# A change to a kernel

A Trainium2 kernel in Tile. Each change is traced through the code before it is run; then its result is given, and at the end why.

## The reference

~~~python
import numpy as np
import jax
import jax.numpy as jnp
def _softmax(x, axis=-1):
    return jax.nn.softmax(x, axis=axis)
def _gelu(x):
    return jax.nn.gelu(x, approximate=True)
def _silu(x):
    return jax.nn.silu(x)
def _sigmoid(x):
    return jax.nn.sigmoid(x)
def _layernorm(x, axis=-1, eps=1e-05):
    m = jnp.mean(x, axis=axis, keepdims=True)
    v = jnp.var(x, axis=axis, keepdims=True)
    return (x - m) / jnp.sqrt(v + eps)
def _scatter_add(tgt, idx, src, axis=0):
    return tgt.at[idx].add(src)
def _segment_sum(src, seg, n):
    return jax.ops.segment_sum(src, seg, n)
kernel_name = 'mk_cond_resid_d1_seqx_r2_4806c4'
def setup_inputs(seed: int=0):
    np.random.seed(seed)
    _w = jnp.asarray
    def _rec_inputs():
        import jax
        import jax.numpy as jnp
        _rk = jax.random.key(seed)
        x = 0.000341 + 1 * jax.random.normal(jax.random.fold_in(_rk, 1), (4, 1024, 512), jnp.float32)
        _lenS = 1024 - jax.random.randint(jax.random.fold_in(_rk, 7), (4,), 0, max(1, 1024 // 4) + 1, jnp.int32)
        _lenS2 = 1024 - jax.random.randint(jax.random.fold_in(_rk, 8), (4,), 0, max(1, 1024 // 4) + 1, jnp.int32)
        cond_512 = -0.003599 + 1.01223 * jax.random.normal(jax.random.fold_in(_rk, 11), (4, 256), jnp.float32)
        return (x, cond_512)
    x, cond_512 = _rec_inputs()
    def _L0_cond_setup():
        import jax, jax.numpy as jnp
        import numpy as np
        B, L, D = (8, 1024, 512)
        key = jax.random.key(seed)
        k0, k1, k2, k3 = jax.random.split(key, 4)
        hidden0 = jax.random.normal(k0, (B, D // 2), dtype=jnp.float32)
        hidden1 = jax.random.normal(k1, (B, D // 2), dtype=jnp.float32)
        x = jax.random.normal(k2, (B, L, D), dtype=jnp.float32)
        W = jax.random.normal(k3, (3 * D, D), dtype=jnp.float32) * (1.0 / np.sqrt(3 * D))
        b = jnp.zeros((D,), dtype=jnp.float32)
        return {'hidden0': hidden0, 'hidden1': hidden1, 'x': x, 'W': W, 'b': b}
    _L0_cond_all = _L0_cond_setup()
    _L0_cond_in = {k: v for k, v in _L0_cond_all.items() if k in ('W', 'b')}
    del _L0_cond_all
    return {'x': x, 'cond_512': cond_512, 'L0_cond_W': _L0_cond_in['W'], 'L0_cond_b': _L0_cond_in['b']}
def reference(x, cond_512, L0_cond_W, L0_cond_b):
    import jax
    import jax.numpy as jnp
    def _L0_cond_ref(hidden0, hidden1, x, W, b):
        import jax, jax.numpy as jnp
        import numpy as np
        B, L, D = (8, 1024, 512)
        hidden = jnp.concatenate([hidden0, hidden1], axis=-1)
        x_mean = jnp.mean(x, axis=1, keepdims=True)
        ones_L = jnp.ones((1, L, 1), dtype=x.dtype)
        fused = jnp.concatenate([x, x_mean * ones_L, hidden[:, None, :] * ones_L], axis=-1)
        relation = jax.nn.relu(jnp.einsum('bld,do->blo', fused, W) + b)
        return relation
    x = x + _L0_cond_ref(cond_512, cond_512, x, L0_cond_W, L0_cond_b)
    return x
_drawn_inputs = setup_inputs
def setup_inputs(seed=0):
    import zlib
    import numpy as np
    out = dict(_drawn_inputs(seed))
    spreads = {'L0_cond_b': (0.0, 0.1)}
    factors = {}
    for name, (base, spread) in spreads.items():
        noise = np.random.default_rng([zlib.crc32(name.encode()), seed]).standard_normal(out[name].shape)
        drawn = base * np.exp(spread * noise) if base else spread * noise
        out[name] = jnp.asarray(drawn.astype(out[name].dtype))
    for name, factor in factors.items():
        out[name] = (out[name] * factor).astype(out[name].dtype)
    return out
~~~

## The kernel

This version passes the check below.

~~~python
from contextlib import ExitStack
import concourse.bass as bass
import concourse.tile as tile
from concourse import mybir
from concourse.masks import make_identity
from concourse._compat import with_exitstack
F32 = mybir.dt.float32
F32R = mybir.dt.float32r
BF16 = mybir.dt.bfloat16
AF = mybir.ActivationFunctionType
ALU = mybir.AluOpType
AX = mybir.AxisListType
PSUM = bass.MemoryType.PSUM
N_WARM = 11
@with_exitstack
def kernel_body(
    ctx: ExitStack,
    tc: tile.TileContext,
    x: bass.AP,
    cond: bass.AP,
    W: bass.AP,
    b: bass.AP,
    out: bass.AP,
):
    nc = tc.nc
    B, L, D = x.shape
    H = cond.shape[1]
    P = 128
    Q = 32
    NQ = P // Q
    J = D // P
    KH = H // P
    T = 512
    NB = T // Q
    GR = L // T
    NG = B * GR
    HT = T // 2
    HB = NB // 2
    NZ = 6
    LEAD = 11
    const = ctx.enter_context(tc.tile_pool(name="const", bufs=1))
    zpool = ctx.enter_context(tc.tile_pool(name="zpool", bufs=NZ))
    spool = ctx.enter_context(tc.tile_pool(name="spool", bufs=J + LEAD))
    small = ctx.enter_context(tc.tile_pool(name="small", bufs=2))
    rpool = ctx.enter_context(tc.tile_pool(name="rpool", bufs=4))
    opool = ctx.enter_context(tc.tile_pool(name="opool", bufs=2))
    ps_o = ctx.enter_context(tc.tile_pool(name="ps_o", bufs=6, space=PSUM))
    ps_x = ctx.enter_context(tc.tile_pool(name="ps_x", bufs=2, space=PSUM))
    ctx.enter_context(tc.manual_schedule())
    xv = x.rearrange("r (g n t) (i d) -> (r g) i t n d", t=Q, n=NB, i=NQ)
    ov = out.rearrange("r (g n t) (i d) -> (r g) i t n d", t=Q, n=NB, i=NQ)
    Wv = W.rearrange("(s i j a) o -> s i a j o", i=NQ, j=J, a=Q)
    def quarter(i):
        return slice(i * Q, (i + 1) * Q)
    ident = const.tile([P, P], F32, name="ident")
    make_identity(nc, ident)
    zs = {}
    def load_x(g, n0=0, n1=NB, engines=(nc.sync,) * 4):
        if g not in zs:
            zs[g] = zpool.tile([P, NB, P], F32, tag="z", name=f"z{g}")
        for i in range(NQ):
            engines[i].dma_start(out=zs[g][quarter(i), n0:n1], in_=xv[g, i, :, n0:n1])
    def load_w(w, s, j0=0, j1=J, engines=(nc.sync,) * 4):
        for i in range(NQ):
            engines[i].dma_start(out=w[quarter(i), j0:j1], in_=Wv[s, i, :, j0:j1])
    both = (nc.sync, nc.sync, nc.scalar, nc.scalar)
    w_x = const.tile([P, J, D], F32, name="w_x")
    w_mean = const.tile([P, J, D], F32, name="w_mean")
    load_x(0, 0, HB, both)
    load_w(w_x, 0, 0, J // 2, both)
    load_w(w_x, 0, J // 2, J)
    c_sb = const.tile([B, H], F32, name="c_sb")
    nc.gpsimd.dma_start(out=c_sb, in_=cond)
    bT = const.tile([P, J], F32, name="bT")
    for i in range(NQ):
        nc.gpsimd.dma_start(
            out=bT[quarter(i)], in_=b.rearrange("(i j a) -> i a j", i=NQ, j=J)[i]
        )
    load_x(0, HB, NB)
    load_x(1)
    load_w(w_mean, 1)
    w_cond = const.tile([P, 2, KH * D], F32, name="w_cond")
    nc.sync.dma_start(
        out=w_cond.rearrange("p s (h o) -> p s h o", h=KH),
        in_=W[2 * D : 3 * D].rearrange("(s h p) o -> p s h o", p=P, h=KH),
    )
    for g in range(2, NZ):
        load_x(g)
    warm = const.tile([P, T], BF16, name="warm")
    nc.vector.memset(warm, 0.0)
    ones = const.tile([P, 1], F32, name="ones")
    nc.vector.memset(ones, 1.0)
    table_warm = const.tile([P, 1], F32, name="table_warm")
    nc.scalar.activation(table_warm, ones, AF.Relu)
    pw = ps_x.tile([P, T], F32, tag="aux", name="pw")
    pt = pw[:, : KH * B].rearrange("p (h b) -> p h b", h=KH)
    cT = const.tile([P, KH, B], F32, name="cT")
    def warm_up(n):
        for _ in range(n):
            nc.tensor.matmul(
                pw[:, KH * B :], lhsT=warm[:, :P], rhs=warm[:, KH * B :], start=True, stop=True
            )
    warm_up(N_WARM - 4)
    for h in range(KH):
        nc.tensor.matmul(
            pt[:, h, :], lhsT=c_sb[:, h * P : (h + 1) * P], rhs=ident[:B, :B],
            start=True, stop=True,
        )
    warm_up(4)
    quarters = const.tile([P, NQ, Q], F32, name="quarters")
    w_hi = const.tile([P, J, D], F32R, name="w_hi")
    w_lo = const.tile([P, J, D], F32R, name="w_lo")
    def given(t):
        return t.rearrange("p (i c a) -> p c i a", i=NQ, c=J)
    def reordered(t):
        return t.rearrange("p (c i a) -> p c i a", c=J, i=NQ)
    def split_w_hi(eng, j):
        out_, in_ = reordered(w_hi[:, j, :]), given(w_x[:, j, :])
        if eng is nc.scalar:
            eng.activation(out_, in_, AF.Copy)
        else:
            eng.tensor_copy(out_, in_)
    def split_w_lo(eng, j):
        eng.tensor_tensor(
            reordered(w_lo[:, j, :]),
            given(w_x[:, j, :]),
            reordered(w_hi[:, j, :].bitcast(F32)),
            ALU.subtract,
        )
    xT, hi, lo = {}, {}, {}
    NS = GR + 1
    sums = const.tile([P, B, J, NS], F32, name="sums")
    nc.gpsimd.memset(sums, 0.0)
    def prep_tiles(g):
        hi[g], lo[g] = [], []
    def turn(g, j, t0=0, t1=T):
        if not t0:
            if g > 1:
                xT[g, j] = ps_x.tile([P, T], F32, tag="aux", name=f"xT{g}_{j}")
            elif not j:
                first = opool.tile([P, J, T], F32, tag="o", name=f"xT{g}")
                for k in range(J):
                    xT[g, k] = first[:, k, :]
            hi[g].append(spool.tile([P, T], F32R, tag="hi", name=f"hi{g}_{j}"))
            lo[g].append(spool.tile([P, T], F32R, tag="lo", name=f"lo{g}_{j}"))
        nc.vector.transpose(
            xT[g, j][:, t0:t1].rearrange("p (n t) -> p n t", t=Q),
            zs[g][:, t0 // Q : t1 // Q, j * Q : (j + 1) * Q],
        )
    def split_hi(g, j, t0=0, t1=T):
        r, s = divmod(g, GR)
        if t0:
            s = NS - 1
        nc.scalar.activation(
            hi[g][j][:, t0:t1], xT[g, j][:, t0:t1], AF.Copy,
            accum_out=sums[:, r, j, s : s + 1],
        )
    def split_lo(g, j, t0=0, t1=T):
        nc.vector.tensor_tensor(
            lo[g][j][:, t0:t1], xT[g, j][:, t0:t1], hi[g][j][:, t0:t1].bitcast(F32),
            ALU.subtract,
        )
    wc = const.tile([P, KH * D], F32, name="wc")
    parts, totals = {}, {}
    def cond_weights(eng):
        eng.tensor_tensor(wc, w_cond[:, 0, :], w_cond[:, 1, :], ALU.add)
    def weigh_cond(r):
        terms = parts[r]
        for k in range(KH):
            nc.scalar.activation(
                terms[:, J + k, :], wc[:, k * D : (k + 1) * D], AF.Copy,
                scale=cT[:, k, r : r + 1],
            )
    def total(r):
        tot = small.tile([P, J], F32, tag="tot", name=f"tot{r}")
        nc.vector.tensor_reduce(tot, sums[:, r], AX.X, ALU.add)
        nc.vector.tensor_scalar(tot, tot, 1.0 / L, None, ALU.mult)
        totals[r] = tot
    def weigh_mean(r):
        parts[r] = small.tile([P, J + KH, D], F32, tag="terms", bufs=1, name=f"terms{r}")
        for j in range(J):
            nc.scalar.activation(
                parts[r][:, j, :], w_mean[:, j, :], AF.Copy, scale=totals[r][:, j : j + 1]
            )
    def add_up(r, eng):
        t = parts[r]
        eng.tensor_tensor(t[:, 0:2, :], t[:, 0:2, :], t[:, 2:4, :], ALU.add)
        eng.tensor_tensor(t[:, 0, :], t[:, 0, :], t[:, 1, :], ALU.add)
        for k in range(KH):
            eng.tensor_tensor(t[:, 0, :], t[:, 0, :], t[:, J + k, :], ALU.add)
    def add_partitions(r):
        terms = parts[r]
        turned = terms[:, 1, :]
        nc.vector.transpose(turned, terms[:, 0, :])
        s = small.tile([P, D // Q], F32, tag="s", name=f"s{r}")
        nc.vector.tensor_reduce(s, turned.rearrange("p (k a) -> p k a", a=Q), AX.X, ALU.add)
        parts[r] = s
    biases = {}
    def bias_term(r):
        pb = ps_x.tile([P, NQ, J], F32, tag="aux", name=f"pb{r}")
        nc.tensor.matmul(
            pb.rearrange("p i c -> p (i c)"), lhsT=quarters.rearrange("p i a -> p (i a)"),
            rhs=parts.pop(r), start=True, stop=True,
        )
        t = small.tile([P, J], F32, tag="bias", name=f"bias{r}")
        for i in range(NQ):
            q = quarter(i)
            nc.vector.tensor_tensor(t[q], pb[q, i, :], bT[q], ALU.add)
        biases[r] = t
    def bank(g, c):
        return ps_o.tile([P, T], F32, tag="po", name=f"po{g}_{c}")
    def passes(g):
        return ((w_hi, hi[g]), (w_lo, hi[g]), (w_hi, lo[g]))
    def product(po, g, c, t0=0, t1=T):
        n = 0
        for w, v in passes(g):
            for j in range(J):
                nc.tensor.matmul(
                    po[:, t0:t1], lhsT=w[:, j, c * P : (c + 1) * P], rhs=v[j][:, t0:t1],
                    start=(n == 0), stop=(n == 3 * J - 1),
                )
                n += 1
    def product_in_order(pos, order, t0, t1):
        for n, (w, v, j) in enumerate(order):
            for c in range(J):
                nc.tensor.matmul(
                    pos[c][:, t0:t1], lhsT=w[:, j, c * P : (c + 1) * P], rhs=v[j][:, t0:t1],
                    start=(n == 0), stop=(n == len(order) - 1),
                )
    outs, ys = {}, {}
    def keep(g, c, po):
        y = rpool.tile([P, T], F32, tag="kept", name=f"kept{g}_{c}")
        nc.scalar.activation(y, po, AF.Copy)
        return y
    def relu(g, c, po, t0=0, t1=T):
        y = rpool.tile([P, T], F32, tag="y", name=f"y{g}_{c}_{t0}")
        nc.scalar.activation(
            y[:, t0:t1], po[:, t0:t1], AF.Relu, bias=biases[g // GR][:, c : c + 1]
        )
        ys[g, c, t0] = y
    def turn_back(g, c, t0=0, t1=T):
        if g not in outs:
            outs[g] = opool.tile([P, NB, P], F32, tag="o", name=f"o{g}")
        nc.vector.transpose(
            outs[g][:, t0 // Q : t1 // Q, c * Q : (c + 1) * Q],
            ys.pop((g, c, t0))[:, t0:t1].rearrange("p (n t) -> p n t", t=Q),
        )
    def add_x(eng, g, n0, n1, c=None):
        d = slice(0, P) if c is None else slice(c * Q, (c + 1) * Q)
        o = outs[g][:, n0:n1, d]
        eng.tensor_tensor(o, o, zs[g][:, n0:n1, d], ALU.add)
    def store(g, n0=0, n1=NB, engines=(nc.sync,) * 4):
        for i in range(NQ):
            engines[i].dma_start(out=ov[g, i, :, n0:n1], in_=outs[g][quarter(i), n0:n1])
    prep_tiles(0)
    prep_tiles(1)
    for j in range(J):
        turn(0, j, 0, HT)
        split_hi(0, j, 0, HT)
    split_w_hi(nc.vector, 0)
    split_w_hi(nc.scalar, 1)
    split_lo(0, 0, 0, HT)
    split_lo(0, 1, 0, HT)
    split_w_hi(nc.vector, 3)
    split_w_hi(nc.scalar, 2)
    split_lo(0, 2, 0, HT)
    split_lo(0, 3, 0, HT)
    for j in range(J):
        split_w_lo(nc.vector if j < J // 2 else nc.gpsimd, j)
    for j in range(J):
        turn(0, j, HT, T)
        split_hi(0, j, HT, T)
    for j in range(J):
        split_lo(0, j, HT, T)
    nc.vector.tensor_copy(cT, pt)
    pos = [bank(0, c) for c in range(J)]
    product_in_order(
        pos,
        [(w_hi, hi[0], 0), (w_hi, hi[0], 1), (w_hi, lo[0], 0), (w_hi, lo[0], 1)]
        + [(w_hi, hi[0], 3), (w_hi, hi[0], 2), (w_hi, lo[0], 3), (w_hi, lo[0], 2)]
        + [(w_lo, hi[0], j) for j in range(J)],
        0, HT,
    )
    for j in range(J):
        turn(1, j)
        split_hi(1, j)
    split_lo(1, 0)
    total(0)
    for j in range(1, J):
        split_lo(1, j)
    delta = small.tile([P, Q], F32, tag="delta", bufs=1, name="delta")
    nc.vector.tensor_reduce(
        delta, ident.rearrange("p (i a) -> p a i", i=NQ), AX.X, ALU.add
    )
    nc.vector.tensor_copy(quarters, delta.unsqueeze(1).to_broadcast([P, NQ, Q]))
    product_in_order(pos, [(w, v, j) for w, v in passes(0) for j in range(J)], HT, T)
    cond_weights(nc.vector)
    weigh_mean(0)
    kept = [keep(0, c, pos[c]) for c in range(J)]
    weigh_cond(0)
    add_up(0, nc.gpsimd)
    waiting = [(0, c, kept[c]) for c in range(J)]
    in_sbuf = {(0, c) for c in range(J)}
    ready, turned = [], []
    todo = [(g, j) for g in range(2, NG) for j in range(J)]
    at = {2 * J - 1: [lambda: add_partitions(0), lambda: bias_term(0)]}
    def split_turned(step):
        while turned:
            g, j = turned.pop(0)
            split_lo(g, j)
            if g % GR == GR - 1:
                r = g // GR
                if j == J - 1:
                    total(r)
                    weigh_mean(r)
                    weigh_cond(r)
                    add_up(r, nc.gpsimd)
                    at[step + 5] = [lambda: add_partitions(r), lambda: bias_term(r)]
    def turn_back_ready():
        while ready:
            g, c = ready.pop(0)
            turn_back(g, c)
            if c == J - 1:
                add_x(nc.gpsimd, g, 0, HB)
                add_x(nc.gpsimd, g, HB, NB)
                store(g)
                if g + NZ < NG:
                    load_x(g + NZ)
    for g in range(1, NG - 1):
        for c in range(J):
            step = g * J + c
            po = bank(g, c)
            product(po, g, c)
            fresh = []
            while waiting and waiting[0][0] // GR in biases and len(fresh) < 2:
                g1, c1, po1 = waiting.pop(0)
                relu(g1, c1, po1)
                fresh.append((g1, c1))
            new = 0
            while todo and new < 2 and todo[0][0] * J + todo[0][1] <= step + LEAD:
                g1, c1 = todo.pop(0)
                if c1 == 0:
                    prep_tiles(g1)
                turn(g1, c1)
                split_hi(g1, c1)
                split_turned(step)
                turned.append((g1, c1))
                new += 1
            if not new:
                split_turned(step)
            if step in at:
                split_turned(step)
            for f in at.pop(step, []):
                f()
            turn_back_ready()
            ready += fresh
            held = [n for n, (g1, c1, po1) in enumerate(waiting) if not (g1, c1) in in_sbuf]
            if len(held) > 4:
                g1, c1, po1 = waiting[held[0]]
                waiting[held[0]] = (g1, c1, keep(g1, c1, po1))
                in_sbuf.add((g1, c1))
            waiting.append((g, c, po))
    g = NG - 1
    for t0 in (0, HT):
        n0, n1 = t0 // Q, (t0 + HT) // Q
        for c in range(J):
            po = bank(g, c)
            product(po, g, c, t0, t0 + HT)
            turn_back_ready()
            for f in at.pop(g * J + c, []) if not t0 else []:
                f()
            while waiting:
                g1, c1, po1 = waiting.pop(0)
                relu(g1, c1, po1)
                turn_back_ready()
                ready.append((g1, c1))
            turn_back_ready()
            relu(g, c, po, t0, t0 + HT)
            turn_back(g, c, t0, t0 + HT)
            add_x(nc.vector if t0 and c == J - 1 else nc.gpsimd, g, n0, n1, c)
        store(g, n0, n1, (nc.sync, nc.sync, nc.sync, nc.gpsimd) if t0 else (nc.sync,) * 4)
_INS = ["x", "cond_512", "L0_cond_W", "L0_cond_b"]
_OUTS = [((4, 1024, 512), "float32")]
def kernel(**inputs):
    import numpy as _np
    import concourse.bacc as _bacc
    import concourse.tile as _tile
    from concourse import mybir as _mybir
    from concourse.bass_utils import run_bass_kernel_spmd as _run
    nc = _bacc.Bacc("TRN2", target_bir_lowering=False, num_devices=1)
    arrays, args = {}, []
    for name in _INS:
        a = _np.ascontiguousarray(inputs[name])
        arrays[f"in_{name}_dram"] = a
        args.append(nc.dram_tensor(f"in_{name}_dram", a.shape, _mybir.dt.from_np(a.dtype), kind="ExternalInput").ap())
    for i, (shape, dtype) in enumerate(_OUTS):
        dt = _mybir.dt.from_np(_np.dtype(dtype))
        args.append(nc.dram_tensor(f"out_{i}_dram", shape, dt, kind="ExternalOutput").ap())
    with _tile.TileContext(nc) as tc:
        kernel_body(tc, *args)
    r = _run(nc, [arrays], core_ids=[0])
    return r.results[0]["out_0_dram"]
~~~

## The check

Each version is built for the chip and then run in the instruction-level simulator with its race detector on. The run must end, and the outputs must be finite and agree with the reference within bounds. A version can fail by a data race, a semaphore race, a deadlock, NaN or inf, wrong values, a read of memory that it has not written, or a refusal by the build. The simulator fills memory that was never written with NaN and refuses most reads of bytes that still belong to an earlier tile. Tile gives a tile its slot at its first write; tiles of one tag take their slots in the order in which the code first writes them, while other ready work may be reordered; a deadlock over slots is found when the kernel is built. The race detector takes semaphore waits and drains, with what follows from them, as order. Queue order serves between TensorE's matmuls and transposes, except in the row-tile case below; on another engine it does not order a compute instruction's write after an earlier compute instruction's read, whatever the distance. It also counts as data races, when nothing orders them, two engines on one PSUM bank and 32-partition quadrant, reads included; two matmuls from different row tiles of one tiling mode into one bank and quadrant; and two Pool instructions in which different Q7 cores both read or both write the same 16 partitions, the cores being counted from each operand's start partition. A wait on an engine's compute instruction covers its earlier compute instructions. Most reads of SBUF or PSUM bytes last written under another tensor's name are refused, padding included.

## Change 1, to the kernel above

~~~diff
--- before.py
+++ after.py
@@ -39,11 +39,12 @@
     NZ = 6
     LEAD = 11
     const = ctx.enter_context(tc.tile_pool(name="const", bufs=1))
+    wpool = ctx.enter_context(tc.tile_pool(name="wpool", bufs=1))
     zpool = ctx.enter_context(tc.tile_pool(name="zpool", bufs=NZ))
-    spool = ctx.enter_context(tc.tile_pool(name="spool", bufs=J + LEAD))
+    spool = ctx.enter_context(tc.tile_pool(name="spool", bufs=J + LEAD + 2))
     small = ctx.enter_context(tc.tile_pool(name="small", bufs=2))
     rpool = ctx.enter_context(tc.tile_pool(name="rpool", bufs=4))
-    opool = ctx.enter_context(tc.tile_pool(name="opool", bufs=2))
+    opool = ctx.enter_context(tc.tile_pool(name="opool", bufs=3))
     ps_o = ctx.enter_context(tc.tile_pool(name="ps_o", bufs=6, space=PSUM))
     ps_x = ctx.enter_context(tc.tile_pool(name="ps_x", bufs=2, space=PSUM))
     ctx.enter_context(tc.manual_schedule())
@@ -64,7 +65,7 @@
         for i in range(NQ):
             engines[i].dma_start(out=w[quarter(i), j0:j1], in_=Wv[s, i, :, j0:j1])
     both = (nc.sync, nc.sync, nc.scalar, nc.scalar)
-    w_x = const.tile([P, J, D], F32, name="w_x")
+    w_x = wpool.tile([P, J, D], F32, tag="w", name="w_x")
     w_mean = const.tile([P, J, D], F32, name="w_mean")
     load_x(0, 0, HB, both)
     load_w(w_x, 0, 0, J // 2, both)
@@ -79,13 +80,6 @@
     load_x(0, HB, NB)
     load_x(1)
     load_w(w_mean, 1)
-    w_cond = const.tile([P, 2, KH * D], F32, name="w_cond")
-    nc.sync.dma_start(
-        out=w_cond.rearrange("p s (h o) -> p s h o", h=KH),
-        in_=W[2 * D : 3 * D].rearrange("(s h p) o -> p s h o", p=P, h=KH),
-    )
-    for g in range(2, NZ):
-        load_x(g)
     warm = const.tile([P, T], BF16, name="warm")
     nc.vector.memset(warm, 0.0)
     ones = const.tile([P, 1], F32, name="ones")
@@ -165,7 +159,8 @@
     def cond_weights(eng):
         eng.tensor_tensor(wc, w_cond[:, 0, :], w_cond[:, 1, :], ALU.add)
     def weigh_cond(r):
-        terms = parts[r]
+        terms = small.tile([P, J + KH, D], F32, tag="terms", bufs=1, name=f"terms{r}")
+        parts[r] = terms
         for k in range(KH):
             nc.scalar.activation(
                 terms[:, J + k, :], wc[:, k * D : (k + 1) * D], AF.Copy,
@@ -176,9 +171,8 @@
         nc.vector.tensor_reduce(tot, sums[:, r], AX.X, ALU.add)
         nc.vector.tensor_scalar(tot, tot, 1.0 / L, None, ALU.mult)
         totals[r] = tot
-    def weigh_mean(r):
-        parts[r] = small.tile([P, J + KH, D], F32, tag="terms", bufs=1, name=f"terms{r}")
-        for j in range(J):
+    def weigh_mean(r, j0=0, j1=J):
+        for j in range(j0, j1):
             nc.scalar.activation(
                 parts[r][:, j, :], w_mean[:, j, :], AF.Copy, scale=totals[r][:, j : j + 1]
             )
@@ -228,10 +222,6 @@
                     start=(n == 0), stop=(n == len(order) - 1),
                 )
     outs, ys = {}, {}
-    def keep(g, c, po):
-        y = rpool.tile([P, T], F32, tag="kept", name=f"kept{g}_{c}")
-        nc.scalar.activation(y, po, AF.Copy)
-        return y
     def relu(g, c, po, t0=0, t1=T):
         y = rpool.tile([P, T], F32, tag="y", name=f"y{g}_{c}_{t0}")
         nc.scalar.activation(
@@ -267,6 +257,13 @@
     split_lo(0, 3, 0, HT)
     for j in range(J):
         split_w_lo(nc.vector if j < J // 2 else nc.gpsimd, j)
+    w_cond = wpool.tile([P, 2, KH * D], F32, tag="w", name="w_cond")
+    nc.sync.dma_start(
+        out=w_cond.rearrange("p s (h o) -> p s h o", h=KH),
+        in_=W[2 * D : 3 * D].rearrange("(s h p) o -> p s h o", p=P, h=KH),
+    )
+    for g in range(2, NZ):
+        load_x(g)
     for j in range(J):
         turn(0, j, HT, T)
         split_hi(0, j, HT, T)
@@ -295,33 +292,37 @@
     nc.vector.tensor_copy(quarters, delta.unsqueeze(1).to_broadcast([P, NQ, Q]))
     product_in_order(pos, [(w, v, j) for w, v in passes(0) for j in range(J)], HT, T)
     cond_weights(nc.vector)
+    kept = opool.tile([P, J, T], F32, tag="o", name="kept")
+    for c in range(J):
+        nc.scalar.activation(kept[:, c, :], pos[c], AF.Copy)
+    weigh_cond(0)
     weigh_mean(0)
-    kept = [keep(0, c, pos[c]) for c in range(J)]
-    weigh_cond(0)
     add_up(0, nc.gpsimd)
-    waiting = [(0, c, kept[c]) for c in range(J)]
-    in_sbuf = {(0, c) for c in range(J)}
+    waiting = [(0, c, kept[:, c, :]) for c in range(J)]
     ready, turned = [], []
     todo = [(g, j) for g in range(2, NG) for j in range(J)]
-    at = {2 * J - 1: [lambda: add_partitions(0), lambda: bias_term(0)]}
+    at = {2 * J - 2: [lambda: add_partitions(0)], 2 * J - 1: [lambda: bias_term(0)]}
     def split_turned(step):
         while turned:
             g, j = turned.pop(0)
             split_lo(g, j)
             if g % GR == GR - 1:
                 r = g // GR
-                if j == J - 1:
+                if j == 1:
+                    weigh_cond(r)
+                elif j == J - 1:
                     total(r)
-                    weigh_mean(r)
-                    weigh_cond(r)
-                    add_up(r, nc.gpsimd)
+                    weigh_mean(r, 0, J // 2)
+                    at[step + 1] = [
+                        lambda: weigh_mean(r, J // 2, J), lambda: add_up(r, nc.gpsimd)
+                    ]
                     at[step + 5] = [lambda: add_partitions(r), lambda: bias_term(r)]
     def turn_back_ready():
         while ready:
             g, c = ready.pop(0)
             turn_back(g, c)
             if c == J - 1:
-                add_x(nc.gpsimd, g, 0, HB)
+                add_x(nc.gpsimd if g % GR else nc.vector, g, 0, HB)
                 add_x(nc.gpsimd, g, HB, NB)
                 store(g)
                 if g + NZ < NG:
@@ -354,11 +355,6 @@
                 f()
             turn_back_ready()
             ready += fresh
-            held = [n for n, (g1, c1, po1) in enumerate(waiting) if not (g1, c1) in in_sbuf]
-            if len(held) > 4:
-                g1, c1, po1 = waiting[held[0]]
-                waiting[held[0]] = (g1, c1, keep(g1, c1, po1))
-                in_sbuf.add((g1, c1))
             waiting.append((g, c, po))
     g = NG - 1
     for t0 in (0, HT):
~~~

### Trace

1. Hunks in order.
 - Pools: a new `wpool` with one buffer, `spool` from 15 to 17 buffers, `opool` from 2 to 3.
 - `w_x` moves to `wpool`, tag "w". `w_cond` later takes the same tag, so both share one 8 KiB slot.
 - The `w_cond` load and `load_x(2..5)` move to after `split_w_lo`.
 - `weigh_cond` now allocates `terms{r}` (tag "terms", bufs=1). `weigh_mean` takes a range j0..j1.
 - `keep` goes away. Group 0 is copied into one `kept` tile of tag "o".
 - `at` becomes {6: add_partitions(0), 7: bias_term(0)}.
 - `split_turned` calls `weigh_cond(r)` at j == 1, half of `weigh_mean` at j == 3, and the rest with `add_up` at step+1.
 - One `add_x` half moves to VectorE for even g. The evacuation of held banks is removed.

2. Space. Each "hi" and "lo" tile is 2 KiB, so two tags with two more buffers add 8 KiB. One more "o" buffer adds 8 KiB. The four "kept" buffers leave (8 KiB), and `w_cond` leaves const (8 KiB). The net is zero beside a passing total, and PSUM pools are untouched.

3. Does `w_cond` overwrite `w_x` too early? The last readers are `split_w_lo` for j = 0..3, traced before the load. The load gets the slot after their release and writes all 2 x 1024 columns under its own name, before `cond_weights` reads. The x loads behind it on the sync queue are needed only from `turn(2, 0)`, and nothing that the splits need stands behind that DMA. Closed by the single-buffer slot.

4. Tag "o": xT0, xT1 and kept take slots 0, 1 and 2. o0 needs xT0 released, by `split_lo(0, ..)`, long before. o1 follows xT1. o2 follows kept, whose last reader is `relu(0, 3)` at step 9. No cycle there. The `add_x` halves on VectorE and GpSimd write disjoint n ranges, and both follow the transposes by tile dependencies.

5. Banks without `keep`. `pos` is released by the four copies. Steps 4 to 9 fill six banks: po1_0..po1_3, po2_0, po2_1. `bias_term(0)` comes at step 7, so step 8 takes relu (0,0),(0,1) and step 9 takes (0,2),(0,3). At step 10 `product(po, 2, 2)` needs a seventh bank, which is free once `relu(1, 0)` reads po1_0. That relu is traced after the product, but on ScalarE, and it needs only the product of step 4, the bias of step 7 and a "y" slot that `turn_back(0, 0)` freed in step 9. TensorE merely stalls. At step 12 five banks are held and at step 13 six, with two relus per step from there. This does not lock.

6. The schedule of `todo`: index n = 4g + j, two per step while n <= step + 11. Step 4 turns 8,9; step 6 turns 12,13; step 7 turns 14,15; step 8 turns 16,17; step 9 turns 18,19; step 10 turns 20,21. Step 11 turns 22, step 12 turns 23, then one per step. Each item's `split_lo`, the last item's apart, follows the next turn, or comes in the same step when `step in at`.

7. Tag "terms" at r = 1. Step 6 is in `at`, so item 13 = (3,1) is split in step 6 and calls `weigh_cond(1)`, which is the first write of terms1. terms0 is last used by `add_partitions(0)`, the entry of `at[6]`, traced just after. ScalarE waits for VectorE. Does VectorE need anything from ScalarE beyond that wait? Between them VectorE has only `split_lo(3, 1)`, whose `split_hi` is earlier on ScalarE. It closes: the stall ends. The unchanged code has the same shape at step 7, `weigh_mean(1)` before `add_partitions(0)`, with only `split_lo(3, 3)` and `total(1)` between, both fed by ScalarE work in front of the wait.

8. r = 1 continued. Step 7 is in `at`, so (3,3) is split in step 7: `total(1)`, `weigh_mean(1, 0, 2)`, `at[8]` and `at[12] = [add_partitions(1), bias_term(1)]`. The lambdas see the r of that call, 1. At step 8 the other half and `add_up(1)` run. All six terms are written before `add_up` reads them.

9. r = 2. Item 21 = (5,1) is turned at step 10, which is not in `at`, so it is split at step 11, after `turn(5, 2)` and `split_hi(5, 2)`. It calls `weigh_cond(2)`: the first write of terms2, with bufs=1. terms1 is still owed to `add_partitions(1)`, of step 12. So ScalarE's activation into terms2 must wait for VectorE's `nc.vector.transpose(turned, terms[:, 0, :])` of step 12.

10. What stands in front of that transpose on VectorE? In step 12: `turn(5, 3)`, then `split_lo(5, 2)`, then, because 12 is in `at`, `split_turned(12)`: `split_lo(5, 3)` and `total(2)`, and only then the entries of `at[12]`. `split_lo(5, 3)` reads `hi[5][3]`, written by `split_hi(5, 3)` on ScalarE in step 12. `total(2)` reads `sums` from the same activation. That `split_hi` stands behind `weigh_cond(2)` on ScalarE.

11. The ring: `weigh_cond(2)` waits for the release of terms1; that needs `add_partitions(1)`; VectorE holds it behind `split_lo(5, 3)`; that needs `split_hi(5, 3)`; ScalarE holds that behind `weigh_cond(2)`. The Trainium skill's PSUM page states that the ScalarE and VectorE queues are strict FIFO, so neither passes its head. Could the scheduler lift `split_hi(5, 3)` or `add_partitions(1)` ahead? The kernel enters `tc.manual_schedule()`, whose name points to the written order on each engine; its lines are not printed. The unchanged code has no such ring: there the first write of terms2 came after `split_lo(5, 3)` and `total(2)`, with its ScalarE suppliers in front.

12. r = 3: (7,1) = 29 is turned at step 18 and split at 19, while `add_partitions(2)` is in `at[17]`, since (5,3) was split at 12. terms2 would be free. Only r = 2 closes the ring.

13. Remaining: `spool` with 17 buffers only loosens the waits. `kept[:, c, :]` is written in full before its relu. No read of unwritten bytes and no changed arithmetic shows up.

14. Weighing: the values hold and the space holds; the one serious place is the single "terms" slot at steps 11 and 12, a ring over ScalarE and VectorE on every schedule that keeps the written order. The forecast is a deadlock, probably found at build; the doubt is whether the scheduler may reorder ready work there.

Verdict before the run: it deadlocks (chance of passing: 27 in 100).

### Result

The version deadlocked.

~~~text
DeadlockException: Deadlock detected!
Tile terms2_608 (needed by I-609, InstActivation from kernel.py::165) is waiting for a slot of tag 'terms' of pool 'small' (bufs=1); all of that tag's slots are held by terms1_434.
If the tiles on a line above must be live at the same time, raise bufs= for their tag or give some of them another tag.
  line 395, in kernel: with _tile.TileContext(nc) as tc:
~~~

## Trying a fix

Steps 9 to 11 of the trace found it: `terms2_608` is the tile whose first write, I-609 in `weigh_cond(2)`, comes at step 11, and `terms1_434` fills the one slot (`bufs=1`) until `add_partitions(1)` at step 12. That release has to precede `split_lo(5, 3)` on VectorE.

~~~diff
--- before.py
+++ after.py
@@ -317,5 +317,6 @@
                         lambda: weigh_mean(r, J // 2, J), lambda: add_up(r, nc.gpsimd)
                     ]
-                    at[step + 5] = [lambda: add_partitions(r), lambda: bias_term(r)]
+                    at[step + 4] = [lambda: add_partitions(r)]
+                    at[step + 5] = [lambda: bias_term(r)]
     def turn_back_ready():
         while ready:
~~~

`add_partitions(1)` moves to step 11. Before it VectorE has `split_lo(5, 1)` and `split_lo(5, 2)`, whose `split_hi` calls both precede `weigh_cond(2)` on ScalarE, so the ring opens. `add_up(1)` was issued at step 8. The keys 8, 11, 12, 13, 16, 17, 22, 25 and 26 do not collide, and no space is added. The remaining risk is a fault hidden behind this one, such as the banks at step 10. Chance of passing: 87 in 100.

The patched version passed the check.

The patched version passed, though it was not run on a chip. It cures the fault for the check and keeps the early `weigh_cond(r)`; it gives up one step of distance between `add_up(r)` and `add_partitions(r)`. No second fault showed. The cause's "has to precede `split_lo(5, 3)`" is too strong: by hand, calling `weigh_cond(r)` at j == 2, behind `split_hi(5, 3)`, also opens the ring (not run).

## Why change 1 failed

The deciding rule is slot reuse, which the message shows at work: the first write into a one-slot tag waits for the last use of the tile before it. With each engine held to its written order, that wait also holds everything written behind it. In the kernel before the change, terms2 was first written at step 12 by `weigh_mean(2)`, behind `split_hi(5, 3)`, so VectorE could reach `add_partitions(1)`.

On a chip. The build stops while the instructions are being ordered, so no program exists and nothing reaches a chip.

The trace in hindsight. Steps 9 to 11 decided it, and they hold. Step 7 is false in "Between them VectorE has only `split_lo(3, 1)`": `split_turned` issues that before `weigh_cond(1)`, so no VectorE instruction lies between. It errs likewise with "only `split_lo(3, 3)` and `total(1)` between", since both precede `weigh_mean(1)`. Neither slip alters its finding. Step 5 goes too far in "two relus per step from there": that holds for steps 13 to 16, while step 17 has none, since `bias_term(2)` comes at its end; no bank runs short by it. Step 11 guessed from a name that `tc.manual_schedule()` keeps the written order; the result shows that no reordering rescued the ring. The step numbers, the bank counts of step 5 and the zero net space of step 2 recount correctly. The patched version showed no second fault, in agreement with steps 12 and 13.

To carry over. When a first write into a tag with no spare buffer is moved earlier on an in-order engine, check for each reuse of the slot, not just the first, whether the old tile's last user waits, by its data or by its place in a queue, for an instruction queued after that write.
